# A change to a kernel

A Trainium2 kernel in raw Bass. Each change is traced through the code before it is run; then its result is given, and at the end why.

## The kernel

This version passes the check below.

~~~python
import concourse.bass as bass
from concourse import mybir
from contextlib import ExitStack
def flamingo_gated_moe(nc, xP, ctxT, g_xattn, g_ffn, sw1T, sw2T, w1T, w2T, gateT, outP):
    f32 = mybir.dt.float32
    bf16 = mybir.dt.bfloat16
    i32 = mybir.dt.int32
    ALU = mybir.AluOpType
    ACT = mybir.ActivationFunctionType
    AX = mybir.AxisListType.X
    ds = bass.ds
    P = 128
    S = 64
    D = 128
    T = xP.shape[1]
    H = sw1T.shape[1]
    E = gateT.shape[1]
    K = 2
    TILES = T // P
    HC = H // P
    G = 4
    GROUPS = TILES // G
    GW = G * D
    EPS = 1e-5
    USED = (K * T + E * (P - 1)) // P
    BLOCKS = -(-USED // 8) * 8
    P_SHIFT = P.bit_length() - 1
    FAR = -3.0e38
    PAIRS = 16
    PARTS = K * TILES // PAIRS
    CHOICES = K * TILES
    X_RING = 24
    W_RING = 6
    Y_RING = 8
    Y_SLOTS = 4
    LOADS = ((0, 1), (1, 2), (2, 4), (4, 6), (6, 8))
    load_of = [next(i for i, (a, b) in enumerate(LOADS) if a <= g < b) for g in range(GROUPS)]
    stack = ExitStack()
    with stack:
        def sb(name, shape, dt=f32):
            return stack.enter_context(nc.sbuf_tensor(name, shape, dt))
        def sem(name):
            return stack.enter_context(nc.semaphore(name))
        n_dram = nc.dram_tensor("n_rows", (T, D), f32, kind="Internal").ap()
        y_dram = nc.dram_tensor("y_rows", (K * T + BLOCKS * P, D), f32, kind="Internal").ap()
        n_rows = n_dram.rearrange("(p t) d -> p (t d)", p=P)
        y_by_choice = y_dram[0:K * T, :].rearrange("(p k t) d -> p k (t d)", p=P, k=K)
        xres = sb("xres", [P, T])
        kT = sb("kT", [D, T])
        nT = sb("nT", [D, T])
        n = sb("n", [P, T])
        sw1 = sb("sw1", [D, H])
        sw2 = sb("sw2", [P, HC * D])
        w2 = sb("w2", [P, E * HC * D])
        w1_ring = sb("w1_ring", [D, W_RING, H])
        gT = sb("gT", [D, E])
        ident = sb("ident", [P, P])
        mask = sb("mask", [P, P])
        ident4 = sb("ident4", [P, G, P], bf16)
        before = sb("before", [P, P], bf16)
        ones = sb("ones", [P, P], bf16)
        lane_row = sb("lane_row", [P, P], bf16)
        block_row = sb("block_row", [P, BLOCKS], bf16)
        choice_row = sb("choice_row", [P, CHOICES], bf16)
        block_start = sb("block_start", [1, BLOCKS])
        lane = sb("lane", [P, 1])
        pad_row = sb("pad_row", [P, BLOCKS])
        rev_expert = sb("rev_expert", [P, E])
        tanh_g = sb("tanh_g", [P, 2])
        stats = sb("stats", [P, 2, 2, G, 6])
        mv1 = sb("mv1", [P, GROUPS, G, 2])
        rstd1 = sb("rstd1", [P, GROUPS, G])
        mv2 = sb("mv2", [P, GROUPS, G, 2])
        rstd2 = sb("rstd2", [P, GROUPS, G])
        shift2 = sb("shift2", [P, GROUPS, G])
        neg_mean = sb("neg_mean", [P, GROUPS, G])
        minus_half = sb("minus_half", [P, G])
        unused = sb("unused", [P, 3])
        q = sb("q", [P, 2, GW])
        scores = sb("scores", [P, 2, GW])
        sT = sb("sT", [P, 2, HC, GW])
        cells = E * TILES
        def by_tile(name):
            return sb(name, [P, TILES, E])
        def by_expert(name):
            return sb(name, [P, E, TILES])
        logit, work, work2 = by_tile("logit"), by_tile("work"), by_tile("work2")
        pick = [by_tile("pick0"), by_tile("pick1")]
        total, upto, where, restart = by_expert("total"), by_expert("upto"), by_expert("where"), by_expert("restart")
        best = sb("best", [P, K, TILES])
        rank = sb("rank", [P, TILES])
        picked = sb("picked", [P, TILES, E], bf16)
        count_i = sb("count_i", [P, E], i32)
        padded = sb("padded", [P, E])
        upto_e = sb("upto_e", [P, E])
        ones_e = sb("ones_e", [P, E])
        start_e = sb("start_e", [P, E])
        passed = sb("passed", [1, BLOCKS, E])
        expert_f = sb("expert_f", [1, BLOCKS])
        weight_at = sb("weight_at", [1, BLOCKS], i32)
        slot = sb("slot", [P, K, TILES])
        slot_i = sb("slot_i", [P, CHOICES], i32)
        slot_lane_i = sb("slot_lane_i", [P, CHOICES], i32)
        slot_block_i = sb("slot_block_i", [P, CHOICES], i32)
        slot_lane = sb("slot_lane", [P, CHOICES], bf16)
        slot_block = sb("slot_block", [P, CHOICES], bf16)
        gate_e = sb("gate_e", [P, TILES])
        gate_d = sb("gate_d", [P, TILES])
        gates = sb("gates", [P, K, TILES])
        at_lane = kT[:, :].bitcast(bf16).rearrange("p (i d) -> p i d", d=P)
        at_block = sb("at_block", [P, CHOICES, 2 * BLOCKS], bf16)
        inverse = sb("inverse", [P, 2 * BLOCKS])
        is_pad = sb("is_pad", [P, BLOCKS])
        dest_f = sb("dest_f", [P, BLOCKS])
        tile_f = sb("tile_f", [P, BLOCKS])
        source_f = sb("source_f", [P, BLOCKS])
        dest = sb("dest", [P, BLOCKS], i32)
        source = sb("source", [P, BLOCKS], i32)
        x_ring = sb("x_ring", [P, X_RING, D])
        xT = sb("xT", [D, 2, P])
        hT = sb("hT", [P, 2, H])
        y = sb("y", [P, Y_RING, D])
        y_in = n[:, 0:Y_SLOTS * K * GW].rearrange("p (j k d) -> p j k d", j=Y_SLOTS, k=K)
        bank = [stack.enter_context(nc.psum_tensor(f"bank{i}", [P, 512], f32)) for i in range(8)]
        ps_s, ps_q, ps_n, ps_logit = bank[0], bank[1], bank[2], bank[3]
        ps_sup, ps_so = [bank[4], bank[5], bank[6]], [bank[7], bank[0]]
        ps_before, ps_total, ps_inverse = bank[1][:, 0:cells], bank[1][:, cells:2 * cells], bank[2]
        ps_x, ps_up, ps_y = [bank[3], bank[1]], [bank[4], bank[5]], [bank[6], bank[7]]
        consts_ready = sem("consts_ready")
        pool_steps = sem("pool_steps")
        small_in = sem("small_in")
        x_in = [sem(f"x_in{i}") for i in range(len(LOADS))]
        ctx_in = [sem(f"ctx_in{i}") for i in range(len(LOADS))]
        sw_in = sem("sw_in")
        w2_in = sem("w2_in")
        tanh_done = sem("tanh_done")
        s_psum = sem("s_psum")
        scores_done = sem("scores_done")
        stats1_part = sem("stats1_part")
        stats1_done = sem("stats1_done")
        rstd1_part = sem("rstd1_part")
        rstd1_done = sem("rstd1_done")
        q_done = sem("q_done")
        attn_psum = sem("attn_psum")
        x1_done = sem("x1_done")
        stats2_part = sem("stats2_part")
        stats2_done = sem("stats2_done")
        scale2_part = sem("scale2_part")
        scale2_done = sem("scale2_done")
        n_done = sem("n_done")
        n_stored = sem("n_stored")
        nT_psum = sem("nT_psum")
        nT_done = sem("nT_done")
        logit_psum = sem("logit_psum")
        route = sem("route")
        gate_gap_done = sem("gate_gap_done")
        gate_exp = sem("gate_exp")
        gates_done = sem("gates_done")
        picked_done = sem("picked_done")
        prefix_psum = sem("prefix_psum")
        prefix_read = sem("prefix_read")
        weight_at_done = sem("weight_at_done")
        onehot_part = sem("onehot_part")
        onehot_done = sem("onehot_done")
        inverse_psum = sem("inverse_psum")
        tables_done = sem("tables_done")
        sup_psum = sem("sup_psum")
        sT_done = sem("sT_done")
        sdown_done = sem("sdown_done")
        shared_done = sem("shared_done")
        gathered = [sem(f"gathered{j}") for j in range(X_RING)]
        scattered = [sem(f"scattered{j}") for j in range(Y_RING)]
        w1_in = [sem(f"w1_in{j}") for j in range(W_RING)]
        xT_psum = sem("xT_psum")
        xT_done = sem("xT_done")
        up_psum = sem("up_psum")
        hT_done = sem("hT_done")
        y_psum = sem("y_psum")
        y_done = sem("y_done")
        y_loaded = [sem(f"y_loaded{j}") for j in range(Y_SLOTS)]
        scaled_done = sem("scaled_done")
        half_done = sem("half_done")
        out_done = sem("out_done")
        stored = sem("stored")
        def at_least(eng, semaphore, value):
            if value > 0:
                eng.wait_ge(semaphore, value)
        def group(g):
            return slice(g * GW, (g + 1) * GW)
        def tile(g, t):
            return slice(g * GW + t * D, g * GW + (t + 1) * D)
        def steps_of(*stages):
            for step in range(GROUPS + max(lag for lag, _ in stages)):
                for lag, stage in stages:
                    if 0 <= step - lag < GROUPS:
                        stage(step - lag)
        block = stack.enter_context(nc.Block())
        @block.sync
        def _(sp):
            def load(i):
                a, b = LOADS[i][0] * GW, LOADS[i][1] * GW
                sp.dma_start(kT[:, a:b], ctxT[:, a:b]).then_inc(ctx_in[i], 16)
                sp.dma_start(xres[:, a:b], xP[:, a:b]).then_inc(x_in[i], 16)
            load(0)
            load(1)
            sp.dma_start(tanh_g[:, 0:1], g_xattn.rearrange("(a n) -> a n", a=1).to_broadcast([P, 1])).then_inc(small_in, 16)
            sp.dma_start(tanh_g[:, 1:2], g_ffn.rearrange("(a n) -> a n", a=1).to_broadcast([P, 1])).then_inc(small_in, 16)
            sp.dma_start(gT[:, :], gateT).then_inc(small_in, 16)
            for i in range(2, len(LOADS)):
                load(i)
            sp.dma_start(sw1[:, :], sw1T).then_inc(sw_in, 16)
            sp.dma_start(sw2[:, :], sw2T).then_inc(sw_in, 16)
            for g in range(GROUPS):
                sp.wait_ge(n_done, G * (g + 1))
                sp.dma_start(n_rows[:, group(g)], n[:, group(g)]).then_inc(n_stored, 16)
            for half in range(2):
                cols = slice(half * E * H // 2, (half + 1) * E * H // 2)
                sp.dma_start(w2[:, cols], w2T[:, cols]).then_inc(w2_in, 16)
            sp.wait_ge(weight_at_done, 1)
            weight_reg = [sp.alloc_register(f"sp_weight{i}") for i in range(2)]
            def load_w1(b):
                slot_w = b % W_RING
                reg = weight_reg[b % 2]
                sp.reg_load(reg, weight_at[0:1, b:b + 1])
                at = sp.snap(reg, min_val=0, max_val=(E - 1) * H)
                at_least(sp, up_psum, b - W_RING + 1)
                sp.dma_start(w1_ring[:, slot_w], w1T[:, ds(at, H)]).then_inc(w1_in[slot_w], 16)
            for b in range(USED):
                load_w1(b)
            for j in range(Y_RING):
                sp.wait_ge(scattered[j], 16 * len(range(j, USED, Y_RING)))
            def load_y(g):
                j = g % Y_SLOTS
                at_least(sp, out_done, g - Y_SLOTS + 1)
                for k in range(K):
                    sp.dma_start(y_in[:, j, k], y_by_choice[:, k, group(g)]).then_inc(y_loaded[j], 16)
            def store_out(g):
                sp.wait_ge(out_done, g + 1)
                sp.dma_start(outP[:, group(g)], xres[:, group(g)]).then_inc(stored, 16)
            for g in range(Y_SLOTS):
                load_y(g)
            for g in range(GROUPS):
                if g + Y_SLOTS < GROUPS:
                    load_y(g + Y_SLOTS)
                store_out(g)
            sp.wait_ge(stored, 16 * GROUPS)
        @block.gpsimd
        def _(pool):
            step = [0]
            def chained(instruction):
                step[0] += 1
                instruction.then_inc(pool_steps, 1)
                pool.wait_ge(pool_steps, step[0])
            chained(pool.memset(ident[:, :], 0.0))
            chained(pool.affine_select(out=ident[:, :], in_=ident[:, :], compare_op=ALU.not_equal, fill=1.0,
                                       base=0, pattern=[[-1, P]], channel_multiplier=1))
            chained(pool.memset(ident4[:, :, :], 0.0))
            chained(pool.affine_select(out=ident4[:, :, :], in_=ident4[:, :, :], compare_op=ALU.not_equal, fill=1.0,
                                       base=0, pattern=[[0, G], [-1, P]], channel_multiplier=1))
            chained(pool.memset(mask[:, :], 1.0))
            chained(pool.affine_select(out=mask[:, :], in_=mask[:, :], compare_op=ALU.is_ge, fill=0.0,
                                       base=0, pattern=[[1, P]], channel_multiplier=-1))
            chained(pool.affine_select(out=mask[:, S:P], in_=mask[:, S:P], compare_op=ALU.is_ge, fill=0.0,
                                       base=-S, pattern=[[0, P - S]], channel_multiplier=1))
            chained(pool.memset(minus_half[:, :], -0.5))
            pool.memset(unused[:, 1:2], 0.0).then_inc(consts_ready, 1)
            def scale1(g):
                pool.wait_ge(stats1_done, g + 1)
                pool.tensor_scalar(rstd1[:, g], mv1[:, g, :, 1], EPS, None, ALU.add).then_inc(rstd1_part, 1)
                pool.wait_ge(rstd1_part, g + 1)
                pool.tensor_tensor(rstd1[:, g], rstd1[:, g], minus_half[:, :], ALU.pow).then_inc(rstd1_done, 1)
            def scale2(g):
                pool.wait_ge(stats2_done, g + 1)
                pool.tensor_scalar(rstd2[:, g], mv2[:, g, :, 1], EPS, None, ALU.add).then_inc(scale2_part, 1)
                pool.tensor_scalar(neg_mean[:, g], mv2[:, g, :, 0], -1.0, None, ALU.mult).then_inc(scale2_part, 1)
                pool.wait_ge(scale2_part, 3 * g + 2)
                pool.tensor_tensor(rstd2[:, g], rstd2[:, g], minus_half[:, :], ALU.pow).then_inc(scale2_part, 1)
                pool.wait_ge(scale2_part, 3 * g + 3)
                pool.tensor_tensor(shift2[:, g], neg_mean[:, g], rstd2[:, g], ALU.mult).then_inc(scale2_done, 1)
            steps_of((0, scale1), (2, scale2))
            chained(pool.memset(before[:, :], 1.0))
            chained(pool.affine_select(out=before[:, :], in_=before[:, :], compare_op=ALU.is_gt, fill=0.0,
                                       base=0, pattern=[[1, P]], channel_multiplier=-1))
            chained(pool.memset(ones[:, :], 1.0))
            chained(pool.memset(ones_e[:, :], 1.0))
            chained(pool.iota(rev_expert[:, :], pattern=[[-1, E]], base=E, channel_multiplier=0,
                              allow_small_or_imprecise_dtypes=True))
            chained(pool.iota(block_start[:, :], pattern=[[P, BLOCKS]], base=0, channel_multiplier=0,
                              allow_small_or_imprecise_dtypes=True))
            chained(pool.iota(lane_row[:, :], pattern=[[1, P]], base=0, channel_multiplier=0,
                              allow_small_or_imprecise_dtypes=True))
            chained(pool.iota(block_row[:, :], pattern=[[1, BLOCKS]], base=0, channel_multiplier=0,
                              allow_small_or_imprecise_dtypes=True))
            chained(pool.iota(choice_row[:, :], pattern=[[1, CHOICES]], base=1, channel_multiplier=0,
                              allow_small_or_imprecise_dtypes=True))
            chained(pool.iota(lane[:, :], pattern=[[0, 1]], base=0, channel_multiplier=1,
                              allow_small_or_imprecise_dtypes=True))
            chained(pool.iota(pad_row[:, :], pattern=[[P, BLOCKS]], base=K * T + 1, channel_multiplier=1,
                              allow_small_or_imprecise_dtypes=True))
            pool.memset(unused[:, 2:3], 0.0).then_inc(consts_ready, 1)
            def gather(b):
                j = b % X_RING
                at_least(pool, xT_psum, b - X_RING + 1)
                pool.indirect_dma_start(out=x_ring[:, j], out_offset=None, in_=n_dram[:, :],
                                        in_offset=bass.IndirectOffsetOnAxis(ap=source[:, b:b + 1], axis=0))\
                    .then_inc(gathered[j], 16)
            def scatter(b):
                j = b % Y_RING
                pool.wait_ge(y_done, b + 1)
                pool.indirect_dma_start(out=y_dram[:, :],
                                        out_offset=bass.IndirectOffsetOnAxis(ap=dest[:, b:b + 1], axis=0),
                                        in_=y[:, j], in_offset=None).then_inc(scattered[j], 16)
            pool.wait_ge(tables_done, 1)
            pool.wait_ge(n_stored, 16 * GROUPS)
            for b in range(X_RING):
                gather(b)
            for b in range(USED):
                scatter(b)
                if b + X_RING < USED:
                    gather(b + X_RING)
            def add_second(g):
                pool.wait_ge(scaled_done, G * (g + 1))
                pool.wait_ge(half_done, G * (g + 1))
                pool.tensor_tensor(xres[:, group(g)], xres[:, group(g)], y_in[:, g % Y_SLOTS, 1], ALU.add)\
                    .then_inc(out_done, 1)
            for g in range(GROUPS):
                add_second(g)
        @block.scalar
        def _(act):
            act.preload_act_table(ACT.Silu)
            act.wait_ge(small_in, 48)
            act.activation(tanh_g[:, :], tanh_g[:, :], ACT.Tanh).then_inc(tanh_done, 1)
            def normalise(g):
                act.wait_ge(scale2_done, g + 1)
                for t in range(G):
                    act.activation(n[:, tile(g, t)], xres[:, tile(g, t)], ACT.Identity,
                                   bias=shift2[:, g, t:t + 1], scale=rstd2[:, g, t:t + 1]).then_inc(n_done, 1)
            def evacuate_nT(g):
                act.wait_ge(nT_psum, g + 1)
                act.activation(nT[:, group(g)], ps_n[:, :], ACT.Copy).then_inc(nT_done, 1)
            steps_of((4, evacuate_nT), (3, normalise))
            def shared_silu(s):
                for c in range(HC):
                    i = HC * s + c
                    act.wait_ge(sup_psum, i + 1)
                    at_least(act, sdown_done, s - 1)
                    act.activation(sT[:, s % 2, c], ps_sup[i % 3][:, :], ACT.Silu).then_inc(sT_done, 1)
            for s in range(GROUPS):
                shared_silu(s)
            act.wait_ge(gate_gap_done, 1)
            act.activation(gate_e[:, :], gate_d[:, :], ACT.Exp).then_inc(gate_exp, 1)
            act.preload_act_table(ACT.Silu)
            def silu(b):
                act.wait_ge(up_psum, b + 1)
                at_least(act, y_psum, b - 1)
                act.activation(hT[:, b % 2], ps_up[b % 2][:, :], ACT.Silu).then_inc(hT_done, 1)
            def evacuate_y(b):
                act.wait_ge(y_psum, b + 1)
                at_least(act, scattered[b % Y_RING], 16 * (b // Y_RING))
                act.activation(y[:, b % Y_RING], ps_y[b % 2][:, 0:D], ACT.Copy).then_inc(y_done, 1)
            silu(0)
            for b in range(USED):
                if b + 1 < USED:
                    silu(b + 1)
                evacuate_y(b)
            def scale_second(g):
                j = g % Y_SLOTS
                act.wait_ge(y_loaded[j], 16 * K * (g // Y_SLOTS + 1))
                for t in range(G):
                    cols = slice(t * D, (t + 1) * D)
                    act.activation(y_in[:, j, 1, cols], y_in[:, j, 1, cols], ACT.Copy,
                                   scale=gates[:, 1, g * G + t:g * G + t + 1]).then_inc(scaled_done, 1)
            act.wait_ge(gates_done, 1)
            for g in range(GROUPS):
                scale_second(g)
        @block.vector
        def _(dve):
            step = [0]
            def chained(instruction):
                step[0] += 1
                instruction.then_inc(route, 1)
                dve.wait_ge(route, step[0])
            def mean_variance(g, mv, which, part):
                for t in range(G):
                    dve.bn_stats(stats[:, which, g % 2, t, :], xres[:, tile(g, t)]).then_inc(part, 1)
                dve.wait_ge(part, G * (g + 1))
                for t in range(G):
                    last = dve.bn_aggr(mv[:, g, t, :], stats[:, which, g % 2, t, :])
                return last
            def statistics(g):
                dve.wait_ge(x_in[load_of[g]], 16)
                mean_variance(g, mv1, 0, stats1_part).then_inc(stats1_done, 1)
            def centre_and_scale(g):
                dve.wait_ge(rstd1_done, g + 1)
                at_least(dve, attn_psum, g - 1)
                for t in range(G):
                    last = dve.tensor_scalar(q[:, g % 2, t * D:(t + 1) * D], xres[:, tile(g, t)], mv1[:, g, t, 0:1],
                                             rstd1[:, g, t:t + 1], ALU.subtract, ALU.mult)
                last.then_inc(q_done, 1)
            def mask_scores(g):
                if g == 0:
                    dve.wait_ge(consts_ready, 1)
                at_least(dve, attn_psum, g - 1)
                dve.wait_ge(s_psum, g + 1)
                dve.tensor_tensor(scores[:, g % 2].rearrange("p (t d) -> p t d", d=P),
                                  ps_s[:, :].rearrange("p (t d) -> p t d", d=P),
                                  mask[:, :].unsqueeze(1).to_broadcast([P, G, P]), ALU.mult).then_inc(scores_done, 1)
            def residual(g):
                if g == 0:
                    dve.wait_ge(tanh_done, 1)
                dve.wait_ge(attn_psum, g + 1)
                dve.scalar_tensor_tensor(out=xres[:, group(g)], in0=ps_q[:, :], scalar=tanh_g[:, 0:1],
                                         in1=xres[:, group(g)], op0=ALU.mult, op1=ALU.add).then_inc(x1_done, 1)
                dve.wait_ge(x1_done, g + 1)
                mean_variance(g, mv2, 1, stats2_part).then_inc(stats2_done, 1)
            steps_of((0, statistics), (1, mask_scores), (1, centre_and_scale), (2, residual))
            def add_shared(s):
                dve.wait_ge(sdown_done, s + 1)
                dve.scalar_tensor_tensor(out=xres[:, group(s)], in0=ps_so[s % 2][:, :], scalar=tanh_g[:, 1:2],
                                         in1=xres[:, group(s)], op0=ALU.mult, op1=ALU.add).then_inc(shared_done, 1)
            dve.wait_ge(logit_psum, GROUPS)
            dve.wait_ge(consts_ready, 2)
            chained(dve.memset(restart[:, :, :], 1.0))
            chained(dve.memset(restart[:, :, 0:1], 0.0))
            chained(dve.tensor_copy(logit[:, :, :], ps_logit[:, 0:cells].rearrange("p (t e) -> p t e", e=E)))
            rev = rev_expert[:, :].unsqueeze(1).to_broadcast([P, TILES, E])
            left = logit
            for k in range(K):
                top = best[:, k].unsqueeze(2)
                chained(dve.tensor_reduce(best[:, k], left[:, :, :], AX, ALU.max))
                chained(dve.tensor_tensor(work[:, :, :], left[:, :, :], top.to_broadcast([P, TILES, E]), ALU.is_equal))
                chained(dve.tensor_tensor(work[:, :, :], work[:, :, :], rev, ALU.mult))
                chained(dve.tensor_reduce(rank[:, :], work[:, :, :], AX, ALU.max))
                chained(dve.tensor_tensor(pick[k][:, :, :], rank[:, :].unsqueeze(2).to_broadcast([P, TILES, E]), rev,
                                          ALU.is_equal))
                if k == 0:
                    chained(dve.scalar_tensor_tensor(out=work2[:, :, :], in0=pick[0][:, :, :], scalar=FAR,
                                                     in1=logit[:, :, :], op0=ALU.mult, op1=ALU.add))
                    left = work2
            dve.tensor_tensor(picked[:, :, :], pick[0][:, :, :], pick[1][:, :, :], ALU.add).then_inc(picked_done, 1)
            dve.tensor_tensor(gate_d[:, :], best[:, 1], best[:, 0], ALU.subtract).then_inc(gate_gap_done, 1)
            dve.wait_ge(prefix_psum, 1)
            expert_tile = "p (e t) -> p e t"
            chained(dve.tensor_copy(total[:, :, :], ps_total.rearrange(expert_tile, t=TILES)))
            chained(dve.tensor_tensor_scan(upto[:, :, :].rearrange("p e t -> p (e t)"),
                                           restart[:, :, :].rearrange("p e t -> p (e t)"),
                                           total[:, :, :].rearrange("p e t -> p (e t)"), 0.0, ALU.mult, ALU.add))
            chained(dve.tensor_scalar(count_i[:, :], upto[:, :, TILES - 1], float(P - 1), None, ALU.add))
            chained(dve.tensor_scalar(count_i[:, :], count_i[:, :], P_SHIFT, P_SHIFT, ALU.logical_shift_right,
                                      ALU.logical_shift_left))
            chained(dve.tensor_copy(padded[:, :], count_i[:, :]))
            chained(dve.tensor_tensor_scan(upto_e[:, :], ones_e[:, :], padded[:, :], 0.0, ALU.mult, ALU.add))
            chained(dve.tensor_tensor(start_e[:, :], upto_e[:, :], padded[:, :], ALU.subtract))
            add_shared(0)
            chained(dve.tensor_tensor(where[:, :, :], upto[:, :, :], total[:, :, :], ALU.subtract))
            chained(dve.tensor_tensor(where[:, :, :], where[:, :, :],
                                      start_e[:, :].unsqueeze(2).to_broadcast([P, E, TILES]), ALU.add))
            chained(dve.tensor_tensor(where[:, :, :], where[:, :, :],
                                      ps_before.rearrange(expert_tile, t=TILES), ALU.add))
            for k in range(K):
                chained(dve.tensor_tensor(work[:, :, :], where[:, :, :].rearrange("p e t -> p t e"), pick[k][:, :, :],
                                          ALU.mult))
                chained(dve.tensor_reduce(slot[:, k], work[:, :, :], AX, ALU.add))
            chained(dve.tensor_copy(slot_i[:, :], slot[:, :, :].rearrange("p k t -> p (k t)")))
            chained(dve.tensor_scalar(slot_lane_i[:, :], slot_i[:, :], P - 1, None, ALU.bitwise_and))
            chained(dve.tensor_scalar(slot_block_i[:, :], slot_i[:, :], P_SHIFT, None, ALU.logical_shift_right))
            chained(dve.tensor_copy(slot_lane[:, :], slot_lane_i[:, :]))
            chained(dve.tensor_copy(slot_block[:, :], slot_block_i[:, :]))
            add_shared(1)
            for part in range(PARTS):
                some = slice(part * PAIRS, (part + 1) * PAIRS)
                dve.tensor_tensor(at_lane[:, some], lane_row[:, :].unsqueeze(1).to_broadcast([P, PAIRS, P]),
                                  slot_lane[:, some].unsqueeze(2).to_broadcast([P, PAIRS, P]), ALU.is_equal)
                dve.tensor_tensor(at_block[:, some, 0:BLOCKS], block_row[:, :].unsqueeze(1).to_broadcast([P, PAIRS, BLOCKS]),
                                  slot_block[:, some].unsqueeze(2).to_broadcast([P, PAIRS, BLOCKS]), ALU.is_equal)\
                    .then_inc(onehot_part, 1)
                dve.wait_ge(onehot_part, 2 * part + 1)
                dve.tensor_scalar(at_block[:, some, BLOCKS:], at_block[:, some, 0:BLOCKS], lane[:, 0:1], None, ALU.mult)\
                    .then_inc(onehot_part, 1)
                dve.wait_ge(onehot_part, 2 * part + 2)
                dve.tensor_tensor(at_block[:, some, 0:BLOCKS], at_block[:, some, 0:BLOCKS],
                                  choice_row[:, some].unsqueeze(2).to_broadcast([P, PAIRS, BLOCKS]), ALU.mult)\
                    .then_inc(onehot_done, 1)
                add_shared(2 + part)
            chained(dve.tensor_tensor(passed[:, :, :], upto_e[0:1, :].unsqueeze(1).to_broadcast([1, BLOCKS, E]),
                                      block_start[:, :].unsqueeze(2).to_broadcast([1, BLOCKS, E]), ALU.is_le))
            chained(dve.tensor_reduce(expert_f[:, :], passed[:, :, :], AX, ALU.add))
            dve.tensor_scalar(weight_at[:, :], expert_f[:, :], float(E - 1), float(H), ALU.min, ALU.mult)\
                .then_inc(weight_at_done, 1)
            dve.wait_ge(inverse_psum, 1)
            chained(dve.tensor_copy(inverse[:, :], ps_inverse[:, 0:2 * BLOCKS]))
            choice, token_lane = inverse[:, 0:BLOCKS], inverse[:, BLOCKS:]
            chained(dve.tensor_scalar(tile_f[:, :], choice, float(TILES) + 0.5, -float(TILES), ALU.is_gt, ALU.mult))
            chained(dve.tensor_tensor(tile_f[:, :], tile_f[:, :], choice, ALU.add))
            chained(dve.scalar_tensor_tensor(out=source_f[:, :], in0=token_lane, scalar=float(TILES),
                                             in1=tile_f[:, :], op0=ALU.mult, op1=ALU.add))
            chained(dve.tensor_scalar(source[:, :], source_f[:, :], -1.0, 0.0, ALU.add, ALU.max))
            chained(dve.scalar_tensor_tensor(out=dest_f[:, :], in0=token_lane, scalar=float(CHOICES),
                                             in1=choice, op0=ALU.mult, op1=ALU.add))
            chained(dve.scalar_tensor_tensor(out=is_pad[:, :], in0=choice, scalar=0.0, in1=pad_row[:, :],
                                             op0=ALU.is_equal, op1=ALU.mult))
            dve.scalar_tensor_tensor(out=dest[:, :], in0=dest_f[:, :], scalar=-1.0, in1=is_pad[:, :],
                                     op0=ALU.add, op1=ALU.add).then_inc(tables_done, 1)
            for s in range(2 + PARTS, GROUPS):
                add_shared(s)
            def evacuate_xT(b):
                dve.wait_ge(xT_psum, b + 1)
                at_least(dve, up_psum, b - 1)
                dve.tensor_copy(xT[:, b % 2], ps_x[b % 2][:, 0:P]).then_inc(xT_done, 1)
            for b in range(USED):
                evacuate_xT(b)
            dve.wait_ge(gate_exp, 1)
            chained(dve.tensor_scalar(gate_d[:, :], gate_e[:, :], 1.0, None, ALU.add))
            chained(dve.reciprocal(gates[:, 0], gate_d[:, :]))
            chained(dve.tensor_tensor(gates[:, 1], gates[:, 0], gate_e[:, :], ALU.mult))
            dve.tensor_scalar(gates[:, :, :], gates[:, :, :], tanh_g[:, 1:2], None, ALU.mult).then_inc(gates_done, 1)
            dve.wait_ge(gates_done, 1)
            def combine(g):
                j = g % Y_SLOTS
                dve.wait_ge(y_loaded[j], 16 * K * (g // Y_SLOTS + 1))
                for t in range(G):
                    dve.scalar_tensor_tensor(out=xres[:, tile(g, t)], in0=y_in[:, j, 0, t * D:(t + 1) * D],
                                             scalar=gates[:, 0, g * G + t:g * G + t + 1], in1=xres[:, tile(g, t)],
                                             op0=ALU.mult, op1=ALU.add).then_inc(half_done, 1)
            for g in range(GROUPS):
                combine(g)
        @block.tensor
        def _(pe):
            def score(g):
                pe.wait_ge(ctx_in[load_of[g]], 16)
                if g == 0:
                    pe.wait_ge(consts_ready, 1)
                at_least(pe, scores_done, g)
                pe.matmul(ps_s[:, :], ident4[:, 0], ident4[:, :, :].rearrange("p t d -> p (t d)"), start=True, stop=False,
                          skip_group_check=True)
                for t in range(G):
                    k_t = kT[:, tile(g, t)]
                    last = pe.matmul(ps_s[:, t * P:(t + 1) * P], k_t, k_t, start=False, stop=(t == G - 1),
                                     skip_group_check=True)
                last.then_inc(s_psum, 1)
            def apply_scores(g):
                pe.wait_ge(scores_done, g + 1)
                pe.wait_ge(q_done, g + 1)
                at_least(pe, x1_done, g)
                for t in range(G):
                    cols = slice(t * P, (t + 1) * P)
                    last = pe.matmul(ps_q[:, cols], scores[:, g % 2, cols], q[:, g % 2, cols], start=True, stop=True)
                last.then_inc(attn_psum, 1)
            def transpose_n(g):
                pe.wait_ge(n_done, G * (g + 1))
                at_least(pe, nT_done, g)
                for t in range(G):
                    last = pe.transpose(ps_n[:, t * P:(t + 1) * P], n[:, tile(g, t)], ident[:, :])
                last.then_inc(nT_psum, 1)
            def logits(g):
                if g == 0:
                    pe.wait_ge(small_in, 48)
                pe.wait_ge(nT_done, g + 1)
                for t in range(G):
                    i = g * G + t
                    last = pe.matmul(ps_logit[:, i * E:(i + 1) * E], nT[:, tile(g, t)], gT[:, :], start=True, stop=True)
                last.then_inc(logit_psum, 1)
            steps_of((2, apply_scores), (0, score), (4, transpose_n), (5, logits))
            def shared_up(s):
                if s == 0:
                    pe.wait_ge(sw_in, 32)
                    pe.wait_ge(scores_done, GROUPS)
                for c in range(HC):
                    i = HC * s + c
                    at_least(pe, sT_done, i - 2)
                    pe.matmul(ps_sup[i % 3][:, :], sw1[:, c * P:(c + 1) * P], nT[:, group(s)],
                              start=True, stop=True).then_inc(sup_psum, 1)
            def shared_down(s):
                pe.wait_ge(sT_done, HC * (s + 1))
                at_least(pe, shared_done, s - 1)
                for t in range(G):
                    cols = slice(t * P, (t + 1) * P)
                    for c in range(HC):
                        last = pe.matmul(ps_so[s % 2][:, cols], sT[:, s % 2, c, cols], sw2[:, c * D:(c + 1) * D],
                                         start=(c == 0), stop=(c == HC - 1))
                last.then_inc(sdown_done, 1)
            def prefix_counts():
                pe.wait_ge(picked_done, 1)
                counted = picked[:, :, :].rearrange("p t e -> p e t")
                pe.matmul(ps_before.rearrange("p (e t) -> p e t", e=E), before[:, :], counted, start=True, stop=True)
                pe.matmul(ps_total.rearrange("p (e t) -> p e t", e=E), ones[:, :], counted, start=True, stop=True)\
                    .then_inc(prefix_psum, 1)
            def invert(part):
                pe.wait_ge(onehot_done, part + 1)
                for i in range(part * PAIRS, (part + 1) * PAIRS):
                    last = pe.matmul(ps_inverse[:, 0:2 * BLOCKS], at_lane[:, i], at_block[:, i], start=(i == 0),
                                     stop=(i == CHOICES - 1))
                if part == PARTS - 1:
                    last.then_inc(inverse_psum, 1)
            shared_up(0)
            for s in range(GROUPS):
                if s + 1 < GROUPS:
                    shared_up(s + 1)
                shared_down(s)
                if s == 1:
                    prefix_counts()
                if s >= 4:
                    invert(s - 4)
            def transpose_rows(b):
                j = b % X_RING
                pe.wait_ge(gathered[j], 16 * (b // X_RING + 1))
                at_least(pe, xT_done, b - 1)
                pe.transpose(ps_x[b % 2][:, 0:P], x_ring[:, j], ident[:, :]).then_inc(xT_psum, 1)
            weight_reg = [pe.alloc_register(f"pe_weight{i}") for i in range(4)]
            def set_weights(b):
                pe.reg_load(weight_reg[b % 4], weight_at[0:1, b:b + 1])
            def up(b):
                pe.wait_ge(xT_done, b + 1)
                pe.wait_ge(w1_in[b % W_RING], 16 * (b // W_RING + 1))
                at_least(pe, hT_done, b - 1)
                for c in range(HC):
                    cols = slice(c * P, (c + 1) * P)
                    last = pe.matmul(ps_up[b % 2][:, cols], w1_ring[:, b % W_RING, cols], xT[:, b % 2],
                                     start=True, stop=True)
                last.then_inc(up_psum, 1)
            def down(b):
                at = pe.snap(weight_reg[b % 4], min_val=0, max_val=(E - 1) * H)
                pe.wait_ge(hT_done, b + 1)
                at_least(pe, y_done, b - 1)
                for c in range(HC):
                    last = pe.matmul(ps_y[b % 2][:, 0:D], hT[:, b % 2, c * P:(c + 1) * P], w2[:, ds(at + c * D, D)],
                                     start=(c == 0), stop=(c == HC - 1))
                last.then_inc(y_psum, 1)
            pe.wait_ge(w2_in, 32)
            pe.wait_ge(weight_at_done, 1)
            pe.wait_ge(tables_done, 1)
            pe.wait_ge(shared_done, GROUPS)
            set_weights(0)
            set_weights(1)
            transpose_rows(0)
            transpose_rows(1)
            up(0)
            for b in range(USED):
                if b + 2 < USED:
                    transpose_rows(b + 2)
                    set_weights(b + 2)
                if b + 1 < USED:
                    up(b + 1)
                down(b)
def kernel(**inputs):
    import numpy as np
    import concourse.bacc as bacc
    from concourse.bass_utils import run_bass_kernel_spmd
    P = 128
    x = np.asarray(inputs["x"])
    B, S, D = x.shape
    T = B * S
    w1, w2 = np.asarray(inputs["L0_ffn_experts_w1"]), np.asarray(inputs["L0_ffn_experts_w2"])
    sw1, sw2 = np.asarray(inputs["L0_ffn_shared_w1"]), np.asarray(inputs["L0_ffn_shared_w2"])
    E, H, _ = w1.shape
    laid_out = {
        "xP": x.reshape(T // P, P, D).transpose(1, 0, 2).reshape(P, T),
        "ctxT": np.asarray(inputs["ctx_1024"]).reshape(T, D).T,
        "g_xattn": np.asarray(inputs["g_xattn"]),
        "g_ffn": np.asarray(inputs["g_ffn"]),
        "sw1T": sw1.T,
        "sw2T": sw2.reshape(D, H // P, P).transpose(2, 1, 0).reshape(P, H),
        "w1T": w1.transpose(2, 0, 1).reshape(D, E * H),
        "w2T": w2.reshape(E, D, H // P, P).transpose(3, 0, 2, 1).reshape(P, E * H),
        "gateT": np.asarray(inputs["L0_ffn_gate_w"]).T,
    }
    nc = bacc.Bacc("TRN2", target_bir_lowering=False, num_devices=1)
    arrays, args = {}, []
    for name, a in laid_out.items():
        a = np.ascontiguousarray(a)
        arrays[f"in_{name}"] = a
        args.append(nc.dram_tensor(f"in_{name}", a.shape, mybir.dt.from_np(a.dtype), kind="ExternalInput").ap())
    out = nc.dram_tensor("out", (P, T), mybir.dt.float32, kind="ExternalOutput").ap()
    flamingo_gated_moe(nc, *args, out)
    r = run_bass_kernel_spmd(nc, [arrays], core_ids=[0])
    return r.results[0]["out"].reshape(P, T // P, D).transpose(1, 0, 2).reshape(B, S, D)
~~~

## The check

Each version is built for the chip and then run in the instruction-level simulator with its race detector on. The run must end, and the outputs must be finite and agree with the reference within bounds. A version can fail by a data race, a semaphore race, a deadlock, NaN or inf, wrong values, a read of memory that it has not written, or a refusal by the build. The simulator fills memory that was never written with NaN and refuses most reads of bytes that still belong to an earlier tile.

## Change 1, to the kernel above

~~~diff
--- before.py
+++ after.py
@@ -33,6 +33,9 @@
     W_RING = 6
     Y_RING = 8
     Y_SLOTS = 4
+    UP_SLOTS = 4
+    X_AHEAD = 4
+    UP_AHEAD = 2
     LOADS = ((0, 1), (1, 2), (2, 4), (4, 6), (6, 8))
     load_of = [next(i for i, (a, b) in enumerate(LOADS) if a <= g < b) for g in range(GROUPS)]
     stack = ExitStack()
@@ -117,15 +120,16 @@
         dest = sb("dest", [P, BLOCKS], i32)
         source = sb("source", [P, BLOCKS], i32)
         x_ring = sb("x_ring", [P, X_RING, D])
-        xT = sb("xT", [D, 2, P])
-        hT = sb("hT", [P, 2, H])
+        xT = sb("xT", [D, 4, P])
+        hT = sb("hT", [P, UP_SLOTS, H])
         y = sb("y", [P, Y_RING, D])
         y_in = n[:, 0:Y_SLOTS * K * GW].rearrange("p (j k d) -> p j k d", j=Y_SLOTS, k=K)
         bank = [stack.enter_context(nc.psum_tensor(f"bank{i}", [P, 512], f32)) for i in range(8)]
         ps_s, ps_q, ps_n, ps_logit = bank[0], bank[1], bank[2], bank[3]
         ps_sup, ps_so = [bank[4], bank[5], bank[6]], [bank[7], bank[0]]
         ps_before, ps_total, ps_inverse = bank[1][:, 0:cells], bank[1][:, cells:2 * cells], bank[2]
-        ps_x, ps_up, ps_y = [bank[3], bank[1]], [bank[4], bank[5]], [bank[6], bank[7]]
+        ps_x, ps_y = [bank[3], bank[1]], [bank[6], bank[7]]
+        ps_up = [bank[4], bank[5], bank[0], bank[2]]
         consts_ready = sem("consts_ready")
         pool_steps = sem("pool_steps")
         small_in = sem("small_in")
@@ -352,16 +356,17 @@
             act.preload_act_table(ACT.Silu)
             def silu(b):
                 act.wait_ge(up_psum, b + 1)
-                at_least(act, y_psum, b - 1)
-                act.activation(hT[:, b % 2], ps_up[b % 2][:, :], ACT.Silu).then_inc(hT_done, 1)
+                at_least(act, y_psum, b - UP_SLOTS + 1)
+                act.activation(hT[:, b % UP_SLOTS], ps_up[b % UP_SLOTS][:, :], ACT.Silu).then_inc(hT_done, 1)
             def evacuate_y(b):
                 act.wait_ge(y_psum, b + 1)
                 at_least(act, scattered[b % Y_RING], 16 * (b // Y_RING))
-                act.activation(y[:, b % Y_RING], ps_y[b % 2][:, 0:D], ACT.Copy).then_inc(y_done, 1)
-            silu(0)
+                act.activation(y[:, b % Y_RING], ps_y[b // 4 % 2][:, b % 4 * D:(b % 4 + 1) * D], ACT.Copy).then_inc(y_done, 1)
+            for b in range(UP_AHEAD):
+                silu(b)
             for b in range(USED):
-                if b + 1 < USED:
-                    silu(b + 1)
+                if b + UP_AHEAD < USED:
+                    silu(b + UP_AHEAD)
                 evacuate_y(b)
             def scale_second(g):
                 j = g % Y_SLOTS
@@ -505,8 +510,8 @@
                 add_shared(s)
             def evacuate_xT(b):
                 dve.wait_ge(xT_psum, b + 1)
-                at_least(dve, up_psum, b - 1)
-                dve.tensor_copy(xT[:, b % 2], ps_x[b % 2][:, 0:P]).then_inc(xT_done, 1)
+                at_least(dve, up_psum, b - 3)
+                dve.tensor_copy(xT[:, b % 4], ps_x[b // 4 % 2][:, b % 4 * P:(b % 4 + 1) * P]).then_inc(xT_done, 1)
             for b in range(USED):
                 evacuate_xT(b)
             dve.wait_ge(gate_exp, 1)
@@ -604,43 +609,44 @@
             def transpose_rows(b):
                 j = b % X_RING
                 pe.wait_ge(gathered[j], 16 * (b // X_RING + 1))
-                at_least(pe, xT_done, b - 1)
-                pe.transpose(ps_x[b % 2][:, 0:P], x_ring[:, j], ident[:, :]).then_inc(xT_psum, 1)
-            weight_reg = [pe.alloc_register(f"pe_weight{i}") for i in range(4)]
+                at_least(pe, xT_done, b - 7)
+                pe.transpose(ps_x[b // 4 % 2][:, b % 4 * P:(b % 4 + 1) * P], x_ring[:, j], ident[:, :]).then_inc(xT_psum, 1)
+            weight_reg = [pe.alloc_register(f"pe_weight{i}") for i in range(8)]
             def set_weights(b):
-                pe.reg_load(weight_reg[b % 4], weight_at[0:1, b:b + 1])
+                pe.reg_load(weight_reg[b % 8], weight_at[0:1, b:b + 1])
             def up(b):
                 pe.wait_ge(xT_done, b + 1)
                 pe.wait_ge(w1_in[b % W_RING], 16 * (b // W_RING + 1))
-                at_least(pe, hT_done, b - 1)
+                at_least(pe, hT_done, b - UP_SLOTS + 1)
                 for c in range(HC):
                     cols = slice(c * P, (c + 1) * P)
-                    last = pe.matmul(ps_up[b % 2][:, cols], w1_ring[:, b % W_RING, cols], xT[:, b % 2],
+                    last = pe.matmul(ps_up[b % UP_SLOTS][:, cols], w1_ring[:, b % W_RING, cols], xT[:, b % 4],
                                      start=True, stop=True)
                 last.then_inc(up_psum, 1)
             def down(b):
-                at = pe.snap(weight_reg[b % 4], min_val=0, max_val=(E - 1) * H)
+                at = pe.snap(weight_reg[b % 8], min_val=0, max_val=(E - 1) * H)
                 pe.wait_ge(hT_done, b + 1)
-                at_least(pe, y_done, b - 1)
+                at_least(pe, y_done, b - 7)
                 for c in range(HC):
-                    last = pe.matmul(ps_y[b % 2][:, 0:D], hT[:, b % 2, c * P:(c + 1) * P], w2[:, ds(at + c * D, D)],
+                    last = pe.matmul(ps_y[b // 4 % 2][:, b % 4 * D:(b % 4 + 1) * D],
+                                     hT[:, b % UP_SLOTS, c * P:(c + 1) * P], w2[:, ds(at + c * D, D)],
                                      start=(c == 0), stop=(c == HC - 1))
                 last.then_inc(y_psum, 1)
             pe.wait_ge(w2_in, 32)
             pe.wait_ge(weight_at_done, 1)
             pe.wait_ge(tables_done, 1)
             pe.wait_ge(shared_done, GROUPS)
-            set_weights(0)
-            set_weights(1)
-            transpose_rows(0)
-            transpose_rows(1)
-            up(0)
+            for b in range(X_AHEAD):
+                set_weights(b)
+                transpose_rows(b)
+            for b in range(UP_AHEAD):
+                up(b)
             for b in range(USED):
-                if b + 2 < USED:
-                    transpose_rows(b + 2)
-                    set_weights(b + 2)
-                if b + 1 < USED:
-                    up(b + 1)
+                if b + X_AHEAD < USED:
+                    transpose_rows(b + X_AHEAD)
+                    set_weights(b + X_AHEAD)
+                if b + UP_AHEAD < USED:
+                    up(b + UP_AHEAD)
                 down(b)
 def kernel(**inputs):
     import numpy as np
~~~

### Trace

1. Hunks in order.
 - Constants: adds UP_SLOTS 4, X_AHEAD 4, UP_AHEAD 2.
 - Buffers: xT goes from 2 to 4 slots, hT from 2 to 4. ps_up becomes banks 4, 5, 0, 2; ps_x stays banks 3, 1; ps_y stays banks 6, 7.
 - Scalar: silu uses hT and ps_up slot b % 4 and waits on y_psum b - 3. evacuate_y reads ps_y bank b // 4 % 2, columns b % 4 * D. Lookahead is 2.
 - Vector: evacuate_xT waits on up_psum b - 3 and reads ps_x bank b // 4 % 2, columns b % 4 * P, into xT slot b % 4.
 - Tensor: transpose_rows waits on xT_done b - 7; eight weight registers; up waits on hT_done b - 3; down waits on y_done b - 7 and writes a quarter of a bank; new prologue and lookaheads.

2. Sizes. LOADS ends at 8, so GROUPS = 8, TILES = 32, T = 4096, CHOICES = 64, PARTS = 4. ps_up is read whole at 512 columns into one hT slot, so H = 512, HC = 4. Two times cells must fit 512 columns, so E is at most 8. With E = 8, USED = (8192 + 1016) // 128 = 71 and BLOCKS = 72. Growth is 1 KiB in xT and 4 KiB in hT. The large tensors are four of 16 KiB, w2 16, sT 16, at_block 18, w1_ring 12, x_ring 12, hT 8, q and scores 8, routing tables 9, plus small ones: roughly 185 KiB against about 208 usable. Space closes.

3. Do the added ps_up banks still hold live data? Bank 0 was ps_s and ps_so[1]; bank 2 was ps_n and ps_inverse. The block phase begins after `pe.wait_ge(shared_done, GROUPS)` and `pe.wait_ge(tables_done, 1)`. All add_shared reads of bank 0 are complete at shared_done 8. The ps_inverse copy is chained before the tables_done instruction. The earlier ps_n reads precede nT_done, which logits waited for. Closed.

4. ps_up and hT reuse. up(4) writes bank 4 after hT_done >= 1, which silu(0) gives. up(37) uses slot 1 after hT_done >= 34, so silu(33) is finished; up(70) uses slot 2 after hT_done >= 67, so silu(66) is finished. silu(4) writes hT slot 0 after y_psum >= 1, which is down(0). Each ps_up slot is a whole bank, so the writer and reader never share one. Closed.

5. xT reuse. evacuate_xT(4) overwrites slot 0 after up_psum >= 1, so up(0) is finished. evacuate_xT(70) waits for 67, so up(66), its slot's prior reader, is finished. Closed.

6. Registers. Iteration b runs set_weights(b + 4) before down(b), so at most five indices are live against eight registers. Register b % 8 is rewritten in iteration b + 4, after down(b). `pe.snap` is taken inside down. Closed. The last load is at index 70, below BLOCKS = 72.

7. Can the waits form a cycle? The prologue runs transposes 0 to 3 with no positive xT_done wait, then up(0) and up(1), needing evacuate_xT 0 and 1, which need only xT_psum. Iteration 0: transpose 4 has wait -3; up(2) needs hT_done -1 and xT_done 3; down(0) needs hT_done 1 from silu(0), queued first. Scalar has silu 0, 1, 2, then evacuate_y(0). Middle, b = 35: transpose 39 needs xT_done 32; up(37) needs hT_done 34, already passed by down(34); down(35) needs y_done 28. silu(37) needs y_psum 34, earlier than evacuate_y(35). Last: down(70) needs y_done 63. Gather 24 needs xT_psum 1, and sits behind scatter(0), which needs y_done 1. PE reaches down(0) with transposes through 4 only. W1 load 6 needs up_psum 1. No cycle.

8. Do packed start flags destroy sums? In ps_y, down(0) writes bank 6 columns 0:128 through four matmuls, then down(1) starts columns 128:256. The Trainium skill's PSUM page says a first matmul clears bits of the whole bank and leaves data alone. Down(0)'s group is finished by then, since matmuls run in program order. The fp32 transposes never accumulate onto each other's columns. Values are safe on this count.

9. Byte-level reuse in the packed banks. ps_x column slot repeats every 8 blocks: transpose 8 waits xT_done >= 1, so evacuate_xT(0) is finished. ps_y repeats likewise: down(8) waits y_done >= 1. No byte is overwritten while unread. Closed for bytes only.

10. Is bank-level separation also kept for ps_x? Transpose 0 writes bank 3 columns 0:128 and raises xT_psum to 1. That releases `dve.tensor_copy(xT[:, b % 4], ps_x[b // 4 % 2][:, b % 4 * P:(b % 4 + 1) * P])` for b = 0, reading bank 3 on all 128 partitions. Transpose 1 writes bank 3 columns 128:256, on the same partitions. Its waits are `gathered[1]` >= 16 and `at_least(pe, xT_done, b - 7)`, which is -6 and emits nothing. Nothing orders transpose 1 against the vector read of block 0. In the old code transpose 1 went to bank 1, and transpose 2 to bank 3 waited for xT_done >= 1, so the read had finished.

11. Does a middle trip repair this? At b = 33, bank index 33 // 4 % 2 = 0, bank 3, columns 128:256. The wait is xT_done >= 26, while the copy of block 32 from bank 3 needs xT_done 33 to be known complete. Still unordered. The PSUM page states that two engines on one bank and quadrant at once collide even at disjoint columns, that the hardware does not arbitrate, and that the guard must be by bank × quadrant.

12. ps_y has the same pattern. down(0) raises y_psum to 1, releasing evacuate_y(0), a scalar read of bank 6 columns 0:128. down(1) writes bank 6 columns 128:256, waiting on hT_done >= 2 and on y_done -6, which is no wait. silu(1) precedes evacuate_y(0) on the scalar queue, so hT_done 2 does not show that read complete. PE may therefore write bank 6 during the read. At b = 70, bank index 17 % 2 = 1: down(70) in bank 7 waits for hT_done 71 and y_done 63, leaving blocks 68 and 69 readable at the same time.

13. Did the prior code already permit such overlap in the block phase? Old `at_least(pe, xT_done, b - 1)` and `at_least(pe, y_done, b - 1)` waited for the previous user of each alternating bank. So the overlap is new.

14. Weighing. Depths, registers, space and wait order close. The first fault met is bank 3: transpose 1 against the vector copy of block 0, with bank 6 following. The ordering gap is certain; actual overlap is probable, because transposes 1 to 3 are issued back to back when gathers have landed. The remaining doubt is whether the detector works by bank or only by bytes, in which case step 9 would let the version through. The forecast is a PSUM bank conflict.

Verdict before the run: it fails with a data race (chance of passing: 30 in 100).

### Result

The version failed with a data race.

~~~text
PsumBankConflict: PSUM bank conflict (core 0): PE WRITE(bank3) and the earlier DVE READ(bank3) both use PSUM bank 3, partitions 0-31, and nothing orders them: the earlier instruction is DVE instruction #247 and engine PE is only synchronized with DVE instructions through #246.
Prior Instruction I-2314 : DVE TensorCopy wait:S[xT_psum]>=1 out=[dt.float32@xT_set:[[512, 128], [1, 128]]] in=[dt.float32@bank3_set:[[512, 128], [1, 128]]]  update:S[xT_done]++1
Current Instruction I-3057 :  PE Matmult wait:S[gathered1]>=16 out=[dt.float32@bank3_set+128:[[512, 128], [1, 128]]] in=[dt.float32@ident_set:[[128, 128], [1, 128]], dt.float32@x_ring_set+128:[[3072, 128], [1, 128]]] start_tensor_calc=True stop_tensor_calc=True is_transpose=True tile_size=(128, 128) tile_position=(0, 0)  update:S[xT_psum]++1
~~~

## Trying a fix

Step 10 found this fault: DVE #247 is the `I-2314` copy reading `bank3_set`, and PE `I-3057`, held only by `gathered1`, writes `bank3_set+128` while synchronized through #246. Step 12's bank 6 and 7 hazard is mended too: consecutive blocks alternate banks, guarded at distance two.

~~~diff
--- before.py
+++ after.py
@@ -362,5 +362,5 @@
                 act.wait_ge(y_psum, b + 1)
                 at_least(act, scattered[b % Y_RING], 16 * (b // Y_RING))
-                act.activation(y[:, b % Y_RING], ps_y[b // 4 % 2][:, b % 4 * D:(b % 4 + 1) * D], ACT.Copy).then_inc(y_done, 1)
+                act.activation(y[:, b % Y_RING], ps_y[b % 2][:, b % 4 * D:(b % 4 + 1) * D], ACT.Copy).then_inc(y_done, 1)
             for b in range(UP_AHEAD):
                 silu(b)
@@ -512,5 +512,5 @@
                 dve.wait_ge(xT_psum, b + 1)
                 at_least(dve, up_psum, b - 3)
-                dve.tensor_copy(xT[:, b % 4], ps_x[b // 4 % 2][:, b % 4 * P:(b % 4 + 1) * P]).then_inc(xT_done, 1)
+                dve.tensor_copy(xT[:, b % 4], ps_x[b % 2][:, b % 4 * P:(b % 4 + 1) * P]).then_inc(xT_done, 1)
             for b in range(USED):
                 evacuate_xT(b)
@@ -610,6 +610,6 @@
                 j = b % X_RING
                 pe.wait_ge(gathered[j], 16 * (b // X_RING + 1))
-                at_least(pe, xT_done, b - 7)
-                pe.transpose(ps_x[b // 4 % 2][:, b % 4 * P:(b % 4 + 1) * P], x_ring[:, j], ident[:, :]).then_inc(xT_psum, 1)
+                at_least(pe, xT_done, b - 1)
+                pe.transpose(ps_x[b % 2][:, b % 4 * P:(b % 4 + 1) * P], x_ring[:, j], ident[:, :]).then_inc(xT_psum, 1)
             weight_reg = [pe.alloc_register(f"pe_weight{i}") for i in range(8)]
             def set_weights(b):
@@ -627,7 +627,7 @@
                 at = pe.snap(weight_reg[b % 8], min_val=0, max_val=(E - 1) * H)
                 pe.wait_ge(hT_done, b + 1)
-                at_least(pe, y_done, b - 7)
+                at_least(pe, y_done, b - 1)
                 for c in range(HC):
-                    last = pe.matmul(ps_y[b // 4 % 2][:, b % 4 * D:(b % 4 + 1) * D],
+                    last = pe.matmul(ps_y[b % 2][:, b % 4 * D:(b % 4 + 1) * D],
                                      hT[:, b % UP_SLOTS, c * P:(c + 1) * P], w2[:, ds(at + c * D, D)],
                                      start=(c == 0), stop=(c == HC - 1))
~~~

Before block b writes its bank, `xT_done` or `y_done` at b - 1 proves block b - 2's read complete; block b - 1 uses the other bank. The tighter waits could deadlock, but transpose b + 4 needs copy b + 2, which needs only up(b - 2), and down(b) needs evacuate_y(b - 2), queued behind silu(b), whose up(b) is already issued. No space is added. A later hidden fault remains possible, but a pass is likely. Chance of passing: 92 in 100.

The patched version passed the check.

The pass confirms that alternating banks with waits at `b - 1` satisfies the check for both `ps_x` and `ps_y`; neither pair of edits was tested alone, and the patched version was not run on a chip. It cures the fault, giving up transposes and down products more than two blocks ahead of evacuation. In the forecast, "needs only up(b - 2)" is false: copy b + 2 also waits for `xT_psum` at b + 3.

## Why change 1 failed

The Trainium skill's PSUM page gives the rule: guard by bank × quadrant, not by address.

In the passing kernel consecutive blocks alternated banks 3 and 1, and `at_least(pe, xT_done, b - 1)` ordered each reuse of a bank.

A run on a chip would go wrong if the two accesses overlap in time: the page records an error and mostly wrong reads, disjoint columns included.

The trace in hindsight. Step 10 decided it, with the pair of accesses and the wait that emits nothing. Step 2 rests on shapes that are not printed, E = 8 among them.

The result settles the doubt in step 14: the checker works by bank and partitions, so the byte-level safety of step 9 does not help.

The second hazard, step 12's `ps_y`, was not reached by the failing run. The patched version mends it as well, so no run showed it alone.

To carry over. When several blocks are packed into columns of one PSUM bank, check that any two accesses by different engines to that bank and quadrant, reads and writes alike, are ordered, directly or through a chain of waits, even where their columns differ.
